# A change to a kernel

A Trainium2 kernel in raw Bass. Each change is traced through the code before it is run; then its result is given, and at the end why.

## The inputs

The reference program's inputs, by name, type and shape:

~~~text
x: float32 [2, 1024, 256]
ctx_768: float32 [2, 77, 192]
L0_xattn_Wq: float32 [256, 1024]
L0_xattn_Wk: float32 [192, 1024]
L0_xattn_Wv: float32 [192, 1024]
L0_xattn_Wo: float32 [1024, 256]
L0_xattn_bo: float32 [256]
L0_ffn_Ws1: float32 [256, 128]
L0_ffn_Ws2: float32 [128, 256]
L0_ffn_W1: float32 [8, 256, 128]
L0_ffn_W2: float32 [8, 128, 256]
L0_ffn_Wr: float32 [256, 8]
~~~

## The kernel

This version passes the check below. Parts that the changes do not touch are left out, as marked.

~~~python
from contextlib import ExitStack
import concourse.bass as bass
from concourse import mybir
from concourse.alu_op_type import AluOpType as ALU
F32 = mybir.dt.float32
F32R = mybir.dt.float32r
I32 = mybir.dt.int32
ACT = mybir.ActivationFunctionType
X = mybir.AxisListType.X
P = 128
EPS = 1e-5
def live(t, tiles):
    return not isinstance(t, int) or 0 <= t < tiles
def program(nc, x, x_t, ctx_t, wq_t, wk, wv, wo, bo, ws1, ws2, w1, w2, wr, out):
    B, TQ, D = x.shape
    TK = ctx_t.shape[1] // B
    DC = ctx_t.shape[0]
    H = wk.shape[1] // P
    E, _, FE = w1.shape
    DCH = D // P
    CP = DC // 2
    BK = B * TK
    HK = H * TK
    HALF = H // 2 * TK
    KC = -(-HK // P)
    KLAST = HK - (KC - 1) * P
    TILES = B * TQ // P
# ... lines 28 to 37 stand in the diff
            return ctx.enter_context(nc.sbuf_tensor(name, shape, dt))
        def psum(name, shape):
            return ctx.enter_context(nc.psum_tensor(name, shape, F32))
        def sem(name):
            return ctx.enter_context(nc.semaphore(name))
        ctx_sb = sb("ctx_sb", [CP, 2, BK])
        wk_sb = sb("wk_sb", [CP, 2, H * P])
        wv_sb = sb("wv_sb", [CP, 2, H * P])
        wqt_sb = sb("wqt_sb", [P, H, D])
        wq_mean = sb("wq_mean", [P, 2, H])
        wo_sb = sb("wo_sb", [P, H, D])
        kt_sb = sb("kt_sb", [P, H, BK])
        vt_sb = sb("vt_sb", [P, H, BK])
        a_hi = sb("a_hi", [P, DCH, B, HK], F32R)
# ... lines 52 to 67 stand in the diff
        pow_pos = sb("pow_pos", [P, TILES])
        x_sb = sb("x_sb", [P, TILES, D])
        xt_sb = sb("xt_sb", [P, DCH, B, TQ])
        xb_sb = sb("xb_sb", [P, 2, D])
        x1_sb = sb("x1_sb", [P, TILES, D])
        y_sb = sb("y_sb", [P, TILES, D])
# ... lines 74 to 81 stand in the diff
        bn1 = sb("bn1", [P, 2, 6])
        bn2 = sb("bn2", [P, 2, 6])
        mv1 = sb("mv1", [P, 2, 2])
        mv2 = sb("mv2", [P, 2, 2])
        var1 = sb("var1", [P, 2])
        rstd1 = sb("rstd1", [P, 2])
        var2 = sb("var2", [P, 2])
        row_max = sb("row_max", [P, 2, H])
        neg_max = sb("neg_max", [P, 2, H])
        sums = sb("sums", [P, 2, H])
        recip = sb("recip", [P, 2, H])
# ... lines 93 to 103 left out
        assert E == H and DCH * FE == D
        w1_sb = wqt_sb[:, :, :].rearrange("p e (c f) -> p e c f", c=DCH)
        w2_sb = wo_sb
# ... lines 107 to 111 left out
        xn = x_sb[:, 0, :]
        xnt = x_sb[:, 1, :].rearrange("p (c n) -> p c n", c=DCH)
        hr = xt_flat[:, 0:E * P].rearrange("p (e n) -> p e n", e=E)
        s_ps = psum("s_ps", [P, 4, 512])
        g_ps = psum("g_ps", [P, 1024])
        o_ps = psum("o_ps", [P, 512])
        f_ps = psum("f_ps", [P, 512])
        routed_banks = [s_ps[:, 2, :], s_ps[:, 3, :], o_ps[:, :], f_ps[:, :]]
        once_banks = [g_ps[:, 0:512], g_ps[:, 512:1024], o_ps[:, :], f_ps[:, :]]
        ctx_in, wk_in, wsr_in, wv_in, wo_in, bo_in = (sem(n) for n in ("ctx_in", "wk_in", "wsr_in", "wv_in", "wo_in", "bo_in"))
        ws2_in = sem("ws2_in")
        wq_in = [sem(f"wq_in{i}") for i in range(2)]
        xt_in = [sem(f"xt_in{i}") for i in range(4)]
        x_in = [sem(f"x_in{i}") for i in range(4)]
        u_out = [sem(f"u_out{b}") for b in range(B)]
        u_in = [sem(f"u_in{b}") for b in range(B)]
        y_out = sem("y_out")
        w12_in = sem("w12_in")
        const_ready = sem("const_ready")
        fill_ready = sem("fill_ready")
        wmean_ready = sem("wmean_ready")
        kt_ready = sem("kt_ready")
        kt_copied = sem("kt_copied")
        vt_ready = sem("vt_ready")
        vt_copied = sem("vt_copied")
        wqs = sem("wqs")
        wq_ready = sem("wq_ready")
# ... lines 139 to 149 stand in the diff
        s_ready = sem("s_ready")
        max_done, negmax_ready = sem("max_done"), sem("negmax_ready")
        exp_done = sem("exp_done")
# ... lines 153 to 175 stand in the diff
        y_pairs = y_sb[:, :, :].rearrange("p (n b) d -> p n b d", b=B)
        x_pairs = x_sb[:, :, :].rearrange("p (n b) d -> p n b d", b=B)
        NB = TQ // P
        GB = NB // 4
        def pairs(eng, first, last, step):
            with eng.Fori(first // 2, last // 2) as j:
                for par in range(2):
                    step(2 * j + par, par)
        def wait_apart(eng, semaphore, count):
            eng.wait_ge(const_ready, 4)
            eng.wait_ge(semaphore, count)
        block = ctx.enter_context(nc.Block())
# ... lines 188 to 199 stand in the diff
                                 xt_rows[:, c, :, i * GB * P:(i + 1) * GB * P]).then_inc(xt_in[i], 16)
# ... lines 201 to 221 stand in the diff
            def store(k):
                sp.wait_ge(y_ready, 2 * k + 2)
                sp.dma_start(out_rows[:, k, :, :], y_sb[:, bass.ds(2 * k, 2), :]).then_inc(y_out, 16)
            keep_x1(0)
            with sp.Fori(1, NB) as k:
                keep_x1(k)
                store(k - 1)
            store(NB - 1)
            sp.wait_ge(y_out, 16 * NB)
            sp.wait_ge(gs, GATE_STEPS)
            any_open = sp.value_load(flag[0:1, 0:1], min_val=0, max_val=1)
            with sp.If(any_open > 0):
                sp.dma_start(w1_sb[:, :, :, :].rearrange("p e c f -> p (e c) f"),
                             w1.rearrange("e (c p) f -> p (e c) f", p=P)).then_inc(w12_in, 16)
                sp.dma_start(w2_sb[:, :, :], w2.rearrange("e p d -> p e d")).then_inc(w12_in, 16)
                with sp.Fori(0, NB) as k:
                    sp.wait_ge(r_acc, 2 * k + 2)
                    sp.dma_start(out_rows[:, k, :, :], y_sb[:, bass.ds(2 * k, 2), :]).then_inc(r_out, 16)
# ... lines 240 to 251 stand in the diff
                        pe.wait_ge(bank_free, g + 1)
                    for h in (2 * g, 2 * g + 1):
                        for c in range(2):
                            mm = pe.matmul(s_ps[:, g, (h % 2) * BK:(h % 2 + 1) * BK], w[:, c, h * P:(h + 1) * P],
                                           ctx_sb[:, c, :], start=c == 0, stop=c == 1)
                    mm.then_inc(ready, 1)
            def make_a():
# ... lines 259 to 267 stand in the diff
                                       kt_sb[:, h, :], start=True, stop=True)
                    mm.then_inc(a_ready, 1)
            def make_u(b):
# ... lines 271 to 279 stand in the diff
                                       wo_sb[:, h, :], start=True, stop=True)
                    mm.then_inc(u_ready, 1)
            def three(out_ap, hi, lo, rhs_hi, rhs_lo, first, last):
                pe.matmul(out_ap, hi, rhs_hi, start=first, stop=False)
                pe.matmul(out_ap, lo, rhs_hi, start=False, stop=False)
                return pe.matmul(out_ap, hi, rhs_lo, start=False, stop=last)
            def scores(t, par):
                pe.wait_ge(xt_ready, t + 1)
# ... lines 288 to 364 stand in the diff
                step(t, t % 2)
            pe.wait_ge(gs, GATE_STEPS - 2)
            pe.matmul(o_ps[0:1, 0:1], gate_any[:, 0:1], mean_of[:, 0:1], start=True, stop=True).then_inc(gs, 1)
            pe.wait_ge(gs, GATE_STEPS)
            any_open = pe.value_load(flag[0:1, 0:1], min_val=0, max_val=1)
            with pe.If(any_open > 0):
                pe.wait_ge(w12_in, 32)
                with pe.Fori(0, TILES) as t:
                    pe.wait_ge(r_x, t + 1)
                    for c in range(DCH):
                        mm = pe.transpose(g_ps[:, c * P:(c + 1) * P], xn[:, c * P:(c + 1) * P], ident[:, :])
                    mm.then_inc(r_xt, 1)
                    pe.wait_ge(r_xtc, t + 1)
                    for e in range(E):
                        for c in range(DCH):
                            mm = pe.matmul(s_ps[:, e // 4, (e % 4) * P:(e % 4 + 1) * P], w1_sb[:, e, c, :], xnt[:, c, :],
                                           start=c == 0, stop=c == DCH - 1)
                    mm.then_inc(r_h, 1)
                    pe.wait_ge(r_hc, t + 1)
                    for e in range(E):
                        mm = pe.matmul(routed_banks[e // 2][:, (e % 2) * D:(e % 2 + 1) * D], hr[:, e, :], w2_sb[:, e, :],
                                       start=True, stop=True)
# ... lines 387 to 399 stand in the diff
                for h in range(half * H // 2, (half + 1) * H // 2):
                    e = act.activation(probs[:, par, h * TK:(h + 1) * TK],
                                       s_ps[:, 2 * par + half, (h - half * H // 2) * TK:(h - half * H // 2 + 1) * TK],
                                       ACT.Exp, bias=neg_max[:, par, h:h + 1], scale=rstd1[:, par:par + 1],
# ... lines 404 to 419 stand in the diff
                               ACT.Copy, scale=SCALE2).then_inc(kt_copied, 1)
            for h in range(H):
                act.wait_ge(a_ready, h + 1)
# ... lines 423 to 445 stand in the diff
                step(t, t % 2)
            act.wait_ge(gs, 2)
            act.activation(gap_e[:, :], gap_s[:, :], ACT.Exp).then_inc(gs, 1)
            act.wait_ge(gs, GATE_STEPS)
            any_open = act.value_load(flag[0:1, 0:1], min_val=0, max_val=1)
            with act.If(any_open > 0):
                with act.Fori(0, TILES) as t:
                    act.wait_ge(r_xt, t + 1)
                    act.activation(xnt, g_ps[:, 0:D].rearrange("p (c n) -> p c n", c=DCH), ACT.Copy).then_inc(r_xtc, 1)
                    act.wait_ge(r_h, t + 1)
                    for i in range(2):
                        a = act.activation(hr[:, 4 * i:4 * i + 4, :].rearrange("p e n -> p (e n)"), s_ps[:, i, :], ACT.Relu)
                    a.then_inc(r_relu, 1)
        @block.gpsimd
        def _(pool):
            def turned_x(t, par):
                if isinstance(t, int) and t % (2 * GB) == 0:
                    pool.wait_ge(xt_in[t // (2 * GB)], 32)
                if not isinstance(t, int) or t >= 2:
                    pool.wait_ge(s_ready, t - 1)
                src = xt_sb[:, :, par, bass.ds((t // 2) * P if isinstance(t, int) else block_col(t, par), P)]
                if isinstance(t, int) and t < 2:
# ... lines 468 to 472 left out
                pool.tensor_tensor(xt_lo[:, par, :, :], src, xt_hi[:, par, :, :].bitcast(F32), ALU.subtract).then_inc(xt_ready, 1)
            def block_col(t, par):
                return (t - par) * (P // 2)
            def rstd_x(t, par):
                pool.wait_ge(var1_done, t + 1)
                pool.tensor_tensor(rstd1[:, par:par + 1], var1[:, par:par + 1], pow_neg[:, :], ALU.pow).then_inc(rstd1_done, 1)
            def normalise(t, par, half):
                pool.wait_ge(recip_ready, 2 * t + half + 1)
                rows = probs[:, par, half * HALF:(half + 1) * HALF].rearrange("p (h k) -> p h k", k=TK)
                hs = slice(half * H // 2, (half + 1) * H // 2)
                pool.tensor_tensor(rows, rows, recip[:, par, hs].unsqueeze(2).broadcast_to([P, H // 2, TK]),
                                   ALU.mult).then_inc(probs_ready, 1)
            def step(t, par):
# ... lines 486 to 495 stand in the diff
            pool.wait_ge(const_ready, 3)
            pool.affine_select(out=ident[:, :], in_=ident[:, :], compare_op=ALU.not_equal, fill=1.0, base=0,
                               pattern=[[-1, P]], channel_multiplier=1).then_inc(const_ready, 1)
            turned_x(0, 0)
# ... lines 500 to 505 stand in the diff
                pool.wait_ge(xt_in[i], 32)
                pool.wait_ge(x_in[i], 32)
            step(0, 0)
            step(1, 1)
            pairs(pool, 2, TILES - 2, step)
            for t in range(TILES - 2, TILES):
                step(t, t % 2)
            pool.wait_ge(rvar2_done, TILES)
            pool.tensor_tensor(rstd2[:, :], rvar2[:, :], pow_pos[:, :], ALU.pow).then_inc(gs, 1)
        @block.vector
        def _(dve):
            def stats_x(t, par):
                dve.bn_stats(bn1[:, par, :], x_sb[:, t, :]).then_inc(bn1_done, 1)
            def aggregate_x(t, par):
                if isinstance(t, int):
                    dve.wait_ge(bn1_done, t + 1)
                dve.bn_aggr(mv1[:, par, :], bn1[:, par, :]).then_inc(mv1_done, 1)
            def variance_x(t, par):
                dve.wait_ge(mv1_done, t + 1)
                if not isinstance(t, int) or t >= 2:
                    dve.wait_ge(rstd1_done, t - 1)
                dve.tensor_scalar(var1[:, par:par + 1], mv1[:, par, 1:2], EPS, None, ALU.add).then_inc(var1_done, 1)
# ... lines 528 to 533 left out
            def variance_x1(t, par):
                dve.wait_ge(mv2_done, t + 1)
                dve.tensor_scalar(var2[:, par:par + 1], mv2[:, par, 1:2], EPS, None, ALU.add).then_inc(var2_done, 1)
            def rvar_x1(t, par):
                dve.wait_ge(var2_done, t + 1)
                dve.reciprocal(rvar2[:, bass.ds(t, 1)], var2[:, par:par + 1]).then_inc(rvar2_done, 1)
            def maxima(t, par):
                dve.wait_ge(s_ready, t + 1)
                dve.tensor_reduce(row_max[:, par, :].rearrange("p (i h) -> p i h", i=2),
                                  s_ps[:, 2 * par:2 * par + 2, 0:HALF].rearrange("p i (h k) -> p i h k", k=TK),
                                  X, ALU.max).then_inc(max_done, 1)
            def neg_maxima(t, par):
                dve.wait_ge(max_done, t + 1)
                dve.wait_ge(rstd1_done, t + 1)
                dve.tensor_scalar(neg_max[:, par, :], row_max[:, par, :], rstd1[:, par:par + 1], -1.0,
                                  ALU.mult, ALU.mult).then_inc(negmax_ready, 1)
            def reciprocals(t, par, half):
                dve.wait_ge(exp_done, 2 * t + half + 1)
# ... lines 552 to 565 stand in the diff
                if not isinstance(t, int) or t >= 2:
                    dve.wait_ge(x1_kept, 8 * (t - par))
                dve.tensor_tensor(x1_tr[:, par, :], o_ps[:, 0:D], xb_sb[:, par, :], ALU.add).then_inc(x1_ready, 1)
            def squares(t, par):
# ... lines 570 to 622 stand in the diff
                dve.tensor_reduce(wq_mean[:, 0, hs], wqt_sb[:, hs, :], X, ALU.add).then_inc(wqs, 1)
                dve.wait_ge(wqs, 2 * i + 1)
                dve.tensor_scalar(wq_mean[:, 1, hs], wq_mean[:, 0, hs], 1.0 / D, None, ALU.mult).then_inc(wqs, 1)
# ... lines 626 to 668 stand in the diff
            dve.tensor_tensor(gap_s[:, :], gap[:, :], rstd2[:, :], ALU.mult).then_inc(gs, 1)
            dve.wait_ge(gs, 3)
            dve.tensor_scalar(gap_d[:, :], gap_e[:, :], 1.0, None, ALU.add).then_inc(gs, 1)
            dve.wait_ge(gs, 4)
            dve.tensor_scalar(gate[:, :], gap_d[:, :], 1.0, None, ALU.is_le).then_inc(gs, 1)
            dve.wait_ge(gs, 5)
            dve.tensor_reduce(gate_any[:, :], gate[:, :], X, ALU.max).then_inc(gs, 1)
            dve.wait_ge(gs, 7)
            dve.tensor_scalar(flag[:, :], o_ps[0:1, 0:1], 0.0, None, ALU.is_gt).then_inc(gs, 1)
            dve.wait_ge(gs, GATE_STEPS)
            any_open = dve.value_load(flag[0:1, 0:1], min_val=0, max_val=1)
            with dve.If(any_open > 0):
                with dve.Fori(0, TILES) as t:
# ... lines 682 to 688 left out
                    dve.tensor_scalar(xn, x1_sb[:, t, :], r_mv[:, 0:1], rstd2[:, bass.ds(t, 1)],
                                      ALU.subtract, ALU.mult).then_inc(r_x, 1)
# ... lines 691 to 693 left out
                    for e in range(E):
                        acc = dve.scalar_tensor_tensor(
                            out=y_sb[:, t, :], in0=routed_banks[e // 2][:, (e % 2) * D:(e % 2 + 1) * D],
                            scalar=gate_e[:, e:e + 1], in1=y_sb[:, t, :], op0=ALU.mult, op1=ALU.add)
# ... lines 698 to 702 left out
def kernel(x, ctx_768, L0_xattn_Wq, L0_xattn_Wk, L0_xattn_Wv, L0_xattn_Wo, L0_xattn_bo,
# ... lines 704 to 709 left out
    arrays = {
# ... lines 711 to 714 left out
        "wk": L0_xattn_Wk, "wv": L0_xattn_Wv, "wo": L0_xattn_Wo, "bo": L0_xattn_bo,
        "ws1": L0_ffn_Ws1, "ws2": L0_ffn_Ws2, "w1": L0_ffn_W1, "w2": L0_ffn_W2, "wr": L0_ffn_Wr,
# ... lines 717 to 724 left out
~~~

## The check

Each version is built for the chip and then run in the instruction-level simulator with its race detector on. The run must end, and the outputs must be finite and agree with the reference within bounds. A version can fail by a data race, a semaphore race, a deadlock, NaN or inf, wrong values, a read of memory that it has not written, or a refusal by the build. The simulator fills memory that was never written with NaN and refuses most reads of bytes that still belong to an earlier tile. The race detector takes semaphore waits and drains, with what follows from them, as order. Queue order serves between TensorE's matmuls and transposes, except in the row-tile case below; on another engine it does not order a compute instruction's write after an earlier compute instruction's read, whatever the distance. It also counts as data races, when nothing orders them, two engines on one PSUM bank and 32-partition quadrant, reads included; two matmuls from different row tiles of one tiling mode into one bank and quadrant; and two Pool instructions in which different Q7 cores both read or both write the same 16 partitions, the cores being counted from each operand's start partition. A wait on an engine's compute instruction covers its earlier compute instructions. Most reads of SBUF or PSUM bytes last written under another tensor's name are refused, padding included.

## Change 1, to the kernel above

~~~diff
--- before.py
+++ after.py
@@ -28,10 +28,11 @@
     NL = FE + E
     SCALE2 = float(P) ** -0.5
     assert B == 2 and FE == P and TILES % 4 == 0 and HALF <= 512 and KC == 5 and DCH == 2
-    WFFN_STEPS = 5
     GATE_STEPS = 8
-    XO = KC * P
+    PB = (KC - 1) * P
+    XO = P
     HO = XO + D
+    assert PB == 512 and HO + P == 512
     u_rows = nc.dram_tensor("u_rows", (B, HK, D), F32, kind="Internal").ap()
     with ExitStack() as ctx:
         def sb(name, shape, dt=F32):
@@ -52,16 +53,12 @@
         a_lo = sb("a_lo", [P, DCH, B, HK], F32R)
         u_stage = sb("u_stage", [TK, B, H, D])
         u_sb = sb("u_sb", [P, B, KC, D])
-        u_hi = sb("u_hi", [P, B, KC, D], F32R)
-        u_lo = sb("u_lo", [P, B, KC, D], F32R)
+        u_hi = sb("u_hi", [P, B, KC - 1, D], F32R)
+        u_lo = sb("u_lo", [P, B, KC - 1, D], F32R)
         bo_sb = sb("bo_sb", [P, D])
         wsr_sb = sb("wsr_sb", [P, DCH, NL])
         wsr_c = sb("wsr_c", [P, DCH, NL])
-        wsr_hi = sb("wsr_hi", [P, DCH, NL], F32R)
-        wsr_lo = sb("wsr_lo", [P, DCH, NL], F32R)
         ws2_sb = sb("ws2_sb", [P, D])
-        ws2_hi = sb("ws2_hi", [P, D], F32R)
-        ws2_lo = sb("ws2_lo", [P, D], F32R)
         ident = sb("ident", [P, P])
         mean_of = sb("mean_of", [P, P])
         pow_neg = sb("pow_neg", [P, 1])
@@ -74,8 +71,9 @@
         xt_hi = sb("xt_hi", [P, 2, DCH, P], F32R)
         xt_lo = sb("xt_lo", [P, 2, DCH, P], F32R)
         probs = sb("probs", [P, 2, KC * P])
-        g_hi = sb("g_hi", [P, HO + P], F32R)
-        g_lo = sb("g_lo", [P, HO + P], F32R)
+        pt_hi = sb("pt_hi", [P, PB], F32R)
+        pt_lo = sb("pt_lo", [P, PB], F32R)
+        g_sb = sb("g_sb", [P, HO + P])
         x1_tr = sb("x1_tr", [P, 2, D])
         h_relu = sb("h_relu", [P, 2, FE])
         h2 = sb("h2", [P, 2, FE])
@@ -139,11 +137,11 @@
         a_ready = sem("a_ready")
         ahi_ready = sem("ahi_ready")
         alo_ready = sem("alo_ready")
-        wffn = sem("wffn")
+        wsr_ready = sem("wsr_ready")
         u_ready = sem("u_ready")
-        u_staged = sem("u_staged")
-        uhi_ready = sem("uhi_ready")
-        ulo_ready = sem("ulo_ready")
+        u_staged = [sem(f"u_staged{b}") for b in range(B)]
+        uhi_ready = [sem(f"uhi_ready{b}") for b in range(B)]
+        ulo_ready = [sem(f"ulo_ready{b}") for b in range(B)]
         bn1_done, mv1_done, var1_done = sem("bn1_done"), sem("mv1_done"), sem("var1_done")
         rstd1_done = sem("rstd1_done")
         xthi_first, xthi_done, xt_ready = sem("xthi_first"), sem("xthi_done"), sem("xt_ready")
@@ -153,23 +151,23 @@
         recip_ready = sem("recip_ready")
         probs_ready = sem("probs_ready")
         xb_ready = sem("xb_ready")
+        pt_done, g_done = sem("pt_done"), sem("g_done")
+        pthi_ready, ptlo_ready = sem("pthi_ready"), sem("ptlo_ready")
         g_ready = sem("g_ready")
-        ghi_ready, glo_ready = sem("ghi_ready"), sem("glo_ready")
         o_ready = sem("o_ready")
         x1_ready = sem("x1_ready")
         x1_kept = sem("x1_kept")
         bn2_done, mv2_done, var2_done, rvar2_done = (sem(n) for n in ("bn2_done", "mv2_done", "var2_done", "rvar2_done"))
-        hl_ready = sem("hl_ready")
+        f_ready = sem("f_ready")
         relu_done, h2_ready = sem("relu_done"), sem("h2_ready")
         top_done, logits_done = sem("top_done"), sem("logits_done")
-        ffn_ready = sem("ffn_ready")
         y_ready = sem("y_ready")
         gs = sem("gs")
         r_x, r_xt, r_xtc, r_h, r_hc, r_y, r_relu, r_acc, r_out, r_dve = (sem(n) for n in ("r_x", "r_xt", "r_xtc", "r_h", "r_hc", "r_y", "r_relu", "r_acc", "r_out", "r_dve"))
-        def second_bank(t):
+        def g_columns(t):
             if not isinstance(t, int):
-                return 512, HO + P
-            return (512 if t < TILES else XO if t == TILES else HO), (XO if t == 0 else HO if t == 1 else HO + P)
+                return 0, HO + P
+            return (0 if t < TILES else XO if t == TILES else HO), (XO if t == 0 else HO if t == 1 else HO + P)
         x_rows = x.rearrange("b (n p) d -> p n b d", p=P)
         out_rows = out.rearrange("b (n p) d -> p n b d", p=P)
         xt_rows = x_t.rearrange("(c p) (b n) -> p c b n", p=P, b=B)
@@ -188,12 +186,12 @@
         @block.sync
         def _(sp):
             sp.dma_start(ctx_sb[:, :, :], ctx_t.rearrange("(c p) n -> p c n", p=CP)).then_inc(ctx_in, 16)
+            sp.dma_start(wv_sb[:, :, :], wv.rearrange("(c p) n -> p c n", p=CP)).then_inc(wv_in, 16)
+            sp.dma_start(wo_sb[:, :, :], wo.rearrange("(h p) d -> p h d", p=P)).then_inc(wo_in, 16)
             sp.dma_start(wk_sb[:, :, :], wk.rearrange("(c p) n -> p c n", p=CP)).then_inc(wk_in, 16)
             for i in range(2):
                 sp.dma_start(wqt_sb[:, i * H // 2:(i + 1) * H // 2, :],
                              wq_t.rearrange("(h p) d -> p h d", p=P)[:, i * H // 2:(i + 1) * H // 2, :]).then_inc(wq_in[i], 16)
-            sp.dma_start(wsr_sb[:, :, 0:FE], ws1.rearrange("(c p) f -> p c f", p=P)).then_inc(wsr_in, 16)
-            sp.dma_start(wsr_sb[:, :, FE:NL], wr.rearrange("(c p) e -> p c e", p=P)).then_inc(wsr_in, 16)
             def load_x(i):
                 for c in range(DCH):
                     sp.dma_start(xt_sb[:, c, :, i * GB * P:(i + 1) * GB * P],
@@ -201,21 +199,20 @@
                 for b in range(B):
                     sp.dma_start(x_pairs[:, i * GB:(i + 1) * GB, b, :], x_rows[:, i * GB:(i + 1) * GB, b, :]).then_inc(x_in[i], 16)
             load_x(0)
-            sp.dma_start(wv_sb[:, :, :], wv.rearrange("(c p) n -> p c n", p=CP)).then_inc(wv_in, 16)
-            sp.dma_start(wo_sb[:, :, :], wo.rearrange("(h p) d -> p h d", p=P)).then_inc(wo_in, 16)
+            sp.dma_start(wsr_sb[:, :, 0:FE], ws1.rearrange("(c p) f -> p c f", p=P)).then_inc(wsr_in, 16)
+            sp.dma_start(wsr_sb[:, :, FE:NL], wr.rearrange("(c p) e -> p c e", p=P)).then_inc(wsr_in, 16)
             sp.dma_start(ws2_sb[:, :], ws2).then_inc(ws2_in, 16)
             sp.dma_start(bo_sb[:, :], bo.rearrange("(a d) -> a d", a=1).broadcast_to([P, D])).then_inc(bo_in, 16)
             for b in range(B):
-                sp.wait_ge(u_staged, 4 * (b + 1))
+                sp.wait_ge(u_staged[b], H // 2)
                 sp.dma_start(u_rows[b].rearrange("(h k) d -> k h d", k=TK), u_stage[:, b, :, :]).then_inc(u_out[b], 16)
+                if b == 0:
+                    for i in range(1, 4):
+                        load_x(i)
                 sp.wait_ge(u_out[b], 16)
                 sp.dma_start(u_sb[:, b, 0:KC - 1, :],
                              u_rows[b, 0:(KC - 1) * P, :].rearrange("(c p) d -> p c d", p=P)).then_inc(u_in[b], 16)
                 sp.dma_start(u_sb[0:KLAST, b, KC - 1, :], u_rows[b, (KC - 1) * P:HK, :]).then_inc(u_in[b], 16)
-                if b == 0:
-                    load_x(1)
-            load_x(2)
-            load_x(3)
             def keep_x1(k):
                 sp.wait_ge(x1_ready, 2 * k + 2)
                 sp.dma_start(x1_sb[:, bass.ds(2 * k, 2), :], x1_tr[:, :, :]).then_inc(x1_kept, 16)
@@ -240,12 +237,6 @@
                 sp.wait_ge(r_out, 16 * NB)
         @block.tensor
         def _(pe):
-            def mean_weights():
-                pe.wait_ge(wsr_in, 32)
-                pe.wait_ge(fill_ready, 1)
-                for c in range(DCH):
-                    mm = pe.matmul(f_ps[:, 0:NL], mean_of[:, :], wsr_sb[:, c, :], start=c == 0, stop=c == DCH - 1)
-                mm.then_inc(wmean_ready, 1)
             def context_rows(w, ready, bank_free):
                 for g in range(H // 2):
                     if bank_free is not None:
@@ -259,9 +250,9 @@
                 for h in range(H):
                     pe.wait_ge(kt_copied, h // 2 + 1)
                     pe.wait_ge(wq_ready, h // (H // 2) + 1)
-                    if h == 3:
-                        pe.wait_ge(wffn, 1)
-                    if h >= 4:
+                    if h < 4:
+                        pe.wait_ge(u_staged[0], h + 1)
+                    else:
                         pe.wait_ge(alo_ready, h - 3)
                     for c in range(DCH):
                         mm = pe.matmul(once_banks[h % 4][:, c * BK:(c + 1) * BK], wqt_sb[:, h, c * P:(c + 1) * P],
@@ -271,9 +262,8 @@
                 for g in range(H // 2):
                     if b == 0:
                         pe.wait_ge(vt_copied, g + 1)
+                    else:
                         pe.wait_ge(alo_ready, H - 3 + g)
-                    else:
-                        pe.wait_ge(u_staged, g + 1)
                     for i in range(2):
                         h = 2 * g + i
                         mm = pe.matmul(once_banks[g][0:TK, i * D:(i + 1) * D], vt_sb[:, h, b * TK:(b + 1) * TK],
@@ -288,77 +278,85 @@
                 if not isinstance(t, int) or t >= 2:
                     pe.wait_ge(exp_done, 2 * t - 2)
                 for half in range(2):
+                    if isinstance(t, int) and t == 0:
+                        pe.wait_ge(alo_ready, (half + 1) * H // 2)
                     for c in range(DCH):
                         cols = slice(half * HALF, (half + 1) * HALF)
                         mm = three(s_ps[:, 2 * par + half, 0:HALF], xt_hi[:, par, c, :], xt_lo[:, par, c, :],
                                    a_hi[:, c, par, cols], a_lo[:, c, par, cols], c == 0, c == DCH - 1)
                 mm.then_inc(s_ready, 1)
-            def step(t, par):
-                if not isinstance(t, int) or t >= 1:
-                    pe.wait_ge(glo_ready, 2 * t)
-                mm = None
+            def transposes(t, par):
                 if live(t, TILES):
                     pe.wait_ge(probs_ready, 2 * t + 1)
                     for c in range(KC):
                         if (c + 1) * P > HALF and c * P <= HALF:
                             pe.wait_ge(probs_ready, 2 * t + 2)
-                        mm = pe.transpose(g_ps[:, c * P:(c + 1) * P], probs[:, par, c * P:(c + 1) * P], ident[:, :])
-                        if (c + 1) * P == 512:
-                            mm.then_inc(g_ready, 1)
+                        to = g_ps[:, c * P:(c + 1) * P]
+                        mm = pe.transpose(to, probs[:, par, c * P:(c + 1) * P], ident[:, :])
+                        if c == KC - 2:
+                            mm.then_inc(pt_done, 1)
+                if live(t - 2, TILES):
+                    pe.wait_ge(h2_ready, t - 1)
+                    mm = pe.transpose(g_ps[:, PB + HO:PB + HO + P], h2[:, par, :], ident[:, :])
                 if live(t - 1, TILES):
                     pe.wait_ge(x1_ready, t)
                     for c in range(DCH):
-                        mm = pe.transpose(g_ps[:, XO + c * P:XO + (c + 1) * P],
+                        mm = pe.transpose(g_ps[:, PB + XO + c * P:PB + XO + (c + 1) * P],
                                           x1_tr[:, 1 - par, c * P:(c + 1) * P], ident[:, :])
+                mm.then_inc(g_done, 1)
+            def ffn(t, par):
+                pe.wait_ge(g_ready, t + 1)
+                if not isinstance(t, int) or t >= 2:
+                    pe.wait_ge(logits_done, t - 1)
+                if not isinstance(t, int) or t >= 3:
+                    pe.wait_ge(y_ready, t - 2)
                 if live(t - 2, TILES):
-                    pe.wait_ge(h2_ready, t - 1)
-                    mm = pe.transpose(g_ps[:, HO:HO + P], h2[:, par, :], ident[:, :])
-                mm.then_inc(g_ready, 1 if live(t, TILES) else 2)
+                    mm = pe.matmul(f_ps[:, 0:D], g_sb[:, HO:HO + P], ws2_sb[:, :], start=True, stop=True)
+                if live(t - 1, TILES):
+                    for c in range(DCH):
+                        mm = pe.matmul(f_ps[:, D:D + NL], g_sb[:, XO + c * P:XO + (c + 1) * P], wsr_c[:, c, :],
+                                       start=c == 0, stop=c == DCH - 1)
+                mm.then_inc(f_ready, 1)
+            def attention(t, par):
+                if isinstance(t, int) and t < 2:
+                    pe.wait_ge(uhi_ready[t], 1)
+                    pe.wait_ge(ulo_ready[t], 1)
+                pe.wait_ge(ptlo_ready, t + 1)
+                for c in range(KC - 1):
+                    three(o_ps[:, 0:D], pt_hi[:, c * P:(c + 1) * P], pt_lo[:, c * P:(c + 1) * P],
+                          u_hi[:, par, c, :], u_lo[:, par, c, :], c == 0, False)
+                pe.wait_ge(g_ready, t + 1)
+                pe.matmul(o_ps[:, 0:D], g_sb[0:KLAST, 0:P], u_sb[0:KLAST, par, KC - 1, :],
+                          start=False, stop=True).then_inc(o_ready, 1)
+            def step(t, par):
+                transposes(t, par)
                 if live(t + 2, TILES):
                     scores(t + 2, par)
+                if live(t - 1, TILES + 1):
+                    ffn(t, par)
                 if live(t, TILES):
-                    if isinstance(t, int) and t < 2:
-                        pe.wait_ge(uhi_ready, t + 1)
-                        pe.wait_ge(ulo_ready, t + 1)
-                    pe.wait_ge(glo_ready, 2 * t + 1)
-                    for c in range(KC):
-                        if (c + 1) * P > 512:
-                            pe.wait_ge(glo_ready, 2 * t + 2)
-                        k = P if c < KC - 1 else KLAST
-                        mm = three(o_ps[:, 0:D], g_hi[0:k, c * P:(c + 1) * P], g_lo[0:k, c * P:(c + 1) * P],
-                                   u_hi[0:k, par, c, :], u_lo[0:k, par, c, :], c == 0, c == KC - 1)
-                    mm.then_inc(o_ready, 1)
-                else:
-                    pe.wait_ge(glo_ready, 2 * t + 2)
-                if live(t - 2, TILES):
-                    pe.wait_ge(logits_done, t - 1)
-                    if not isinstance(t, int) or t >= 3:
-                        pe.wait_ge(y_ready, t - 2)
-                    three(f_ps[:, 0:D], g_hi[:, HO:HO + P], g_lo[:, HO:HO + P],
-                          ws2_hi[:, :], ws2_lo[:, :], True, True).then_inc(ffn_ready, 1)
-                if live(t - 1, TILES):
-                    for c in range(DCH):
-                        cols = slice(XO + c * P, XO + (c + 1) * P)
-                        mm = three(f_ps[:, D:D + NL], g_hi[:, cols], g_lo[:, cols],
-                                   wsr_hi[:, c, :], wsr_lo[:, c, :], c == 0, c == DCH - 1)
-                    mm.then_inc(hl_ready, 1)
-            mean_weights()
+                    attention(t, par)
             pe.wait_ge(ctx_in, 16)
-            pe.wait_ge(wk_in, 16)
-            context_rows(wk_sb, kt_ready, None)
-            make_a()
             pe.wait_ge(wv_in, 16)
-            context_rows(wv_sb, vt_ready, kt_copied)
+            context_rows(wv_sb, vt_ready, None)
             pe.wait_ge(wo_in, 16)
             make_u(0)
-            pe.wait_ge(vt_copied, H // 2)
+            pe.wait_ge(wk_in, 16)
+            context_rows(wk_sb, kt_ready, vt_copied)
+            make_a()
             scores(0, 0)
+            make_u(1)
             scores(1, 1)
-            make_u(1)
+            pe.wait_ge(u_staged[1], H // 2)
             pe.wait_ge(const_ready, 4)
-            pe.wait_ge(u_staged, H)
-            pe.wait_ge(wffn, WFFN_STEPS)
+            pe.wait_ge(wsr_in, 32)
+            pe.wait_ge(fill_ready, 2)
+            for c in range(DCH):
+                mm = pe.matmul(f_ps[:, 0:NL], mean_of[:, :], wsr_sb[:, c, :], start=c == 0, stop=c == DCH - 1)
+            mm.then_inc(wmean_ready, 1)
             step(0, 0)
+            pe.wait_ge(wsr_ready, 1)
+            pe.wait_ge(ws2_in, 16)
             step(1, 1)
             pairs(pe, 2, TILES - 2, step)
             for t in range(TILES - 2, TILES + 2):
@@ -387,13 +385,13 @@
                     mm.then_inc(r_y, 1)
         @block.scalar
         def _(act):
-            def hi_of_transposes(t, par):
+            def copy_transposes(t, par):
                 if live(t, TILES):
-                    act.wait_ge(g_ready, 2 * t + 1)
-                    act.activation(g_hi[:, 0:512], g_ps[:, 0:512], ACT.Copy).then_inc(ghi_ready, 1)
-                act.wait_ge(g_ready, 2 * t + 2)
-                lo, hi = second_bank(t)
-                act.activation(g_hi[:, lo:hi], g_ps[:, lo:hi], ACT.Copy).then_inc(ghi_ready, 1 if live(t, TILES) else 2)
+                    act.wait_ge(pt_done, t + 1)
+                    act.activation(pt_hi[:, :], g_ps[:, 0:PB], ACT.Copy).then_inc(pthi_ready, 1)
+                act.wait_ge(g_done, t + 1)
+                lo, hi = g_columns(t)
+                act.activation(g_sb[:, lo:hi], g_ps[:, PB + lo:PB + hi], ACT.Copy).then_inc(g_ready, 1)
             def exps(t, par, half):
                 if half == 0:
                     act.wait_ge(negmax_ready, t + 1)
@@ -404,16 +402,25 @@
                                        accum_out=sums[:, par, h:h + 1])
                 e.then_inc(exp_done, 1)
             def relu(t, par):
-                act.wait_ge(hl_ready, t + 1)
+                act.wait_ge(f_ready, t + 1)
                 act.activation(h_relu[:, par, :], f_ps[:, D:D + FE], ACT.Relu).then_inc(relu_done, 1)
             def step(t, par):
-                hi_of_transposes(t, par)
+                copy_transposes(t, par)
+                if isinstance(t, int) and t == 0:
+                    exps(1, 1, 0)
                 if live(t + 1, TILES):
                     exps(t + 1, 1 - par, 1)
+                if live(t - 1, TILES):
+                    relu(t - 1, 1 - par)
                 if live(t + 2, TILES):
                     exps(t + 2, par, 0)
-                if live(t - 1, TILES):
-                    relu(t - 1, 1 - par)
+            def hi_of_u(b):
+                act.wait_ge(u_in[b], 32)
+                act.activation(u_hi[:, b, :, :], u_sb[:, b, 0:KC - 1, :], ACT.Copy).then_inc(uhi_ready[b], 1)
+            for g in range(H // 2):
+                act.wait_ge(u_ready, g + 1)
+                act.activation(u_stage[:, 0, 2 * g:2 * g + 2, :].rearrange("p h d -> p (h d)"),
+                               once_banks[g][0:TK, 0:2 * D], ACT.Copy).then_inc(u_staged[0], 1)
             for g in range(H // 2):
                 act.wait_ge(kt_ready, g + 1)
                 act.activation(kt_sb[:, 2 * g:2 * g + 2, :].rearrange("p h n -> p (h n)"), s_ps[:, g, 0:2 * BK],
@@ -423,23 +430,11 @@
                 act.activation(a_hi[:, :, :, h * TK:(h + 1) * TK],
                                once_banks[h % 4][:, 0:DCH * BK].rearrange("p (c b k) -> p c b k", c=DCH, b=B),
                                ACT.Copy).then_inc(ahi_ready, 1)
-            def stage_u(b):
-                for g in range(H // 2):
-                    act.wait_ge(u_ready, b * H // 2 + g + 1)
-                    act.activation(u_stage[:, b, 2 * g:2 * g + 2, :].rearrange("p h d -> p (h d)"),
-                                   once_banks[g][0:TK, 0:2 * D], ACT.Copy).then_inc(u_staged, 1)
-            def hi_of_u(b):
-                act.wait_ge(u_in[b], 32)
-                act.activation(u_hi[:, b, 0:KC - 1, :], u_sb[:, b, 0:KC - 1, :], ACT.Copy)
-                act.activation(u_hi[0:KLAST, b, KC - 1, :], u_sb[0:KLAST, b, KC - 1, :], ACT.Copy).then_inc(uhi_ready, 1)
-            stage_u(0)
+            hi_of_u(0)
             exps(0, 0, 0)
-            stage_u(1)
             exps(0, 0, 1)
-            exps(1, 1, 0)
-            hi_of_u(0)
+            step(0, 0)
             hi_of_u(1)
-            step(0, 0)
             step(1, 1)
             pairs(act, 2, TILES - 2, step)
             for t in range(TILES - 2, TILES + 2):
@@ -486,10 +481,10 @@
                 normalise(t, par, 0)
                 if live(t + 2, TILES):
                     turned_x(t + 2, par)
-                pool.tensor_tensor(xb_sb[:, par, :], x_sb[:, t, :], bo_sb[:, :], ALU.add).then_inc(xb_ready, 1)
                 if not isinstance(t, int) or 1 <= t < TILES - 1:
                     rstd_x(t + 1, 1 - par)
                 normalise(t, par, 1)
+                pool.tensor_tensor(xb_sb[:, par, :], x_sb[:, t, :], bo_sb[:, :], ALU.add).then_inc(xb_ready, 1)
             pool.memset(ident[:, :], 0.0).then_inc(const_ready, 1)
             pool.memset(pow_neg[:, :], -0.5).then_inc(const_ready, 1)
             pool.memset(pow_pos[:, :], 0.5).then_inc(const_ready, 1)
@@ -500,6 +495,9 @@
             turned_x(1, 1)
             rstd_x(0, 0)
             rstd_x(1, 1)
+            pool.wait_ge(uhi_ready[0], 1)
+            pool.tensor_tensor(u_lo[:, 0, :, :], u_sb[:, 0, 0:KC - 1, :], u_hi[:, 0, :, :].bitcast(F32),
+                               ALU.subtract).then_inc(ulo_ready[0], 1)
             pool.wait_ge(bo_in, 16)
             pool.wait_ge(x_in[0], 32)
             for i in range(1, 4):
@@ -552,14 +550,9 @@
                 hs = slice(half * H // 2, (half + 1) * H // 2)
                 dve.reciprocal(recip[:, par, hs], sums[:, par, hs]).then_inc(recip_ready, 1)
             def lo_of_transposes(t, par):
-                if live(t, TILES):
-                    dve.wait_ge(ghi_ready, 2 * t + 1)
-                    dve.tensor_tensor(g_lo[:, 0:512], g_ps[:, 0:512], g_hi[:, 0:512].bitcast(F32),
-                                      ALU.subtract).then_inc(glo_ready, 1)
-                dve.wait_ge(ghi_ready, 2 * t + 2)
-                lo, hi = second_bank(t)
-                dve.tensor_tensor(g_lo[:, lo:hi], g_ps[:, lo:hi], g_hi[:, lo:hi].bitcast(F32),
-                                  ALU.subtract).then_inc(glo_ready, 1 if live(t, TILES) else 2)
+                dve.wait_ge(pthi_ready, t + 1)
+                dve.tensor_tensor(pt_lo[:, :], g_ps[:, 0:PB], pt_hi[:, :].bitcast(F32),
+                                  ALU.subtract).then_inc(ptlo_ready, 1)
             def attended(t, par):
                 dve.wait_ge(o_ready, t + 1)
                 dve.wait_ge(xb_ready, t + 1)
@@ -570,53 +563,53 @@
                 dve.wait_ge(relu_done, t + 1)
                 dve.tensor_tensor(h2[:, par, :], h_relu[:, par, :], h_relu[:, par, :], ALU.mult).then_inc(h2_ready, 1)
             def top_logits(t, par):
-                wait_apart(dve, hl_ready, t + 1)
+                wait_apart(dve, f_ready, t + 1)
                 dve.max(top8[:, par, :], f_ps[:, D + FE:D + NL]).then_inc(top_done, 1)
                 dve.tensor_copy(logits[:, t, :], f_ps[:, D + FE:D + NL]).then_inc(logits_done, 1)
                 dve.wait_ge(top_done, t + 1)
                 dve.tensor_tensor(gap[:, bass.ds(t, 1)], top8[:, par, 1:2], top8[:, par, 0:1], ALU.subtract)
             def result(t, par):
-                dve.wait_ge(ffn_ready, t + 1)
+                dve.wait_ge(f_ready, t + 2)
                 dve.wait_ge(rvar2_done, t + 1)
                 dve.wait_ge(x1_kept, 8 * (t - par) + 16)
                 dve.scalar_tensor_tensor(out=y_sb[:, t, :], in0=f_ps[:, 0:D], scalar=rvar2[:, bass.ds(t, 1)],
                                          in1=x1_sb[:, t, :], op0=ALU.mult, op1=ALU.add).then_inc(y_ready, 1)
             def step(t, par):
-                if live(t + 1, TILES):
-                    reciprocals(t + 1, 1 - par, 0)
-                if live(t + 2, TILES):
-                    stats_x(t + 2, par)
+                if live(t, TILES):
+                    lo_of_transposes(t, par)
                 if live(t - 1, TILES):
                     stats_x1(t - 1, 1 - par)
+                if live(t + 2, TILES):
+                    aggregate_x(t + 2, par)
                 if live(t - 1, TILES):
                     aggregate_x1(t - 1, 1 - par)
                 if live(t + 2, TILES):
-                    aggregate_x(t + 2, par)
-                if live(t - 1, TILES):
-                    variance_x1(t - 1, 1 - par)
-                if live(t + 2, TILES):
                     variance_x(t + 2, par)
-                if live(t - 1, TILES):
-                    rvar_x1(t - 1, 1 - par)
-                lo_of_transposes(t, par)
-                if live(t + 2, TILES):
                     maxima(t + 2, par)
+                if isinstance(t, int) and t == 0:
+                    reciprocals(1, 1, 0)
                 if live(t + 1, TILES):
                     reciprocals(t + 1, 1 - par, 1)
                 if live(t + 2, TILES):
                     neg_maxima(t + 2, par)
-                if live(t, TILES):
-                    attended(t, par)
                 if live(t - 1, TILES):
+                    variance_x1(t - 1, 1 - par)
                     squares(t - 1, 1 - par)
+                    rvar_x1(t - 1, 1 - par)
                     top_logits(t - 1, 1 - par)
                 if live(t - 2, TILES):
                     result(t - 2, par)
+                if live(t + 3, TILES):
+                    stats_x(t + 3, 1 - par)
+                if live(t, TILES):
+                    attended(t, par)
+                if live(t + 2, TILES):
+                    reciprocals(t + 2, par, 0)
             dve.memset(mean_of[:, :], 1.0 / D).then_inc(fill_ready, 1)
             dve.memset(probs[:, :, HK:KC * P], 0.0).then_inc(fill_ready, 1)
-            dve.wait_ge(wmean_ready, 1)
-            dve.tensor_tensor(wsr_c[:, :, :], wsr_sb[:, :, :],
-                              f_ps[:, 0:NL].unsqueeze(1).broadcast_to([P, DCH, NL]), ALU.subtract).then_inc(wffn, 1)
+            for g in range(H // 2):
+                dve.wait_ge(vt_ready, g + 1)
+                dve.tensor_copy(vt_sb[:, 2 * g:2 * g + 2, :].rearrange("p h n -> p (h n)"), s_ps[:, g, 0:2 * BK]).then_inc(vt_copied, 1)
             for i in range(2):
                 hs = slice(i * H // 2, (i + 1) * H // 2)
                 dve.wait_ge(wq_in[i], 16)
@@ -626,43 +619,39 @@
                 dve.wait_ge(wqs, 2 * i + 2)
                 dve.tensor_tensor(wqt_sb[:, hs, :], wqt_sb[:, hs, :],
                                   wq_mean[:, 1, hs].unsqueeze(2).broadcast_to([P, H // 2, D]), ALU.subtract).then_inc(wq_ready, 1)
+            dve.wait_ge(x_in[0], 32)
+            for t in range(3):
+                stats_x(t, t % 2)
+                if t < 2:
+                    aggregate_x(t, t)
+                    variance_x(t, t)
             for h in range(H):
                 dve.wait_ge(ahi_ready, h + 1)
                 at = (slice(None), slice(None), slice(None), slice(h * TK, (h + 1) * TK))
                 dve.tensor_tensor(a_lo[at], once_banks[h % 4][:, 0:DCH * BK].rearrange("p (c b k) -> p c b k", c=DCH, b=B),
                                   a_hi[at].bitcast(F32), ALU.subtract).then_inc(alo_ready, 1)
+            maxima(0, 0)
+            neg_maxima(0, 0)
             for g in range(H // 2):
-                dve.wait_ge(vt_ready, g + 1)
-                dve.tensor_copy(vt_sb[:, 2 * g:2 * g + 2, :].rearrange("p h n -> p (h n)"), s_ps[:, g, 0:2 * BK]).then_inc(vt_copied, 1)
-            dve.wait_ge(x_in[0], 32)
-            for t in range(2):
-                stats_x(t, t)
-                aggregate_x(t, t)
-                variance_x(t, t)
-            dve.wait_ge(wffn, 1)
-            dve.tensor_copy(wsr_hi[:, :, :], wsr_c[:, :, :]).then_inc(wffn, 1)
-            dve.wait_ge(ws2_in, 16)
-            dve.tensor_copy(ws2_hi[:, :], ws2_sb[:, :]).then_inc(wffn, 1)
-            dve.wait_ge(wffn, 3)
-            dve.tensor_tensor(wsr_lo[:, :, :], wsr_c[:, :, :], wsr_hi[:, :, :].bitcast(F32), ALU.subtract).then_inc(wffn, 1)
-            dve.tensor_tensor(ws2_lo[:, :], ws2_sb[:, :], ws2_hi[:, :].bitcast(F32), ALU.subtract).then_inc(wffn, 1)
-            for t in range(2):
-                maxima(t, t)
-                neg_maxima(t, t)
-            for half in range(2):
-                reciprocals(0, 0, half)
-            for b in range(B):
-                dve.wait_ge(uhi_ready, b + 1)
-                dve.tensor_tensor(u_lo[:, b, 0:KC - 1, :], u_sb[:, b, 0:KC - 1, :],
-                                  u_hi[:, b, 0:KC - 1, :].bitcast(F32), ALU.subtract)
-                dve.tensor_tensor(u_lo[0:KLAST, b, KC - 1, :], u_sb[0:KLAST, b, KC - 1, :],
-                                  u_hi[0:KLAST, b, KC - 1, :].bitcast(F32), ALU.subtract).then_inc(ulo_ready, 1)
+                dve.wait_ge(u_ready, H // 2 + g + 1)
+                dve.tensor_copy(u_stage[:, 1, 2 * g:2 * g + 2, :].rearrange("p h d -> p (h d)"),
+                                once_banks[g][0:TK, 0:2 * D]).then_inc(u_staged[1], 1)
+                if g >= 2:
+                    reciprocals(0, 0, g - 2)
+            maxima(1, 1)
+            neg_maxima(1, 1)
+            dve.wait_ge(wmean_ready, 1)
+            dve.tensor_tensor(wsr_c[:, :, :], wsr_sb[:, :, :],
+                              f_ps[:, 0:NL].unsqueeze(1).broadcast_to([P, DCH, NL]), ALU.subtract).then_inc(wsr_ready, 1)
             for i in range(1, 4):
                 dve.wait_ge(x_in[i], 32)
             step(0, 0)
+            dve.wait_ge(uhi_ready[1], 1)
+            dve.tensor_tensor(u_lo[:, 1, :, :], u_sb[:, 1, 0:KC - 1, :], u_hi[:, 1, :, :].bitcast(F32),
+                              ALU.subtract).then_inc(ulo_ready[1], 1)
             step(1, 1)
-            pairs(dve, 2, TILES - 2, step)
-            for t in range(TILES - 2, TILES + 2):
+            pairs(dve, 2, TILES - 4, step)
+            for t in range(TILES - 4, TILES + 2):
                 step(t, t % 2)
             dve.wait_ge(gs, 1)
             dve.wait_ge(y_ready, TILES)
~~~

### Trace

1. Hunks in order.
- Constants: PB=512, XO=128, HO=384; `WFFN_STEPS` goes.
- u_hi/u_lo shrink to KC-1 chunks; wsr and ws2 hi/lo go.
- g_hi/g_lo become pt_hi, pt_lo, g_sb.
- Semaphores: wsr_ready, per-b u_staged/uhi_ready/ulo_ready, pt_done, g_done, pthi_ready, ptlo_ready, f_ready.
- SP: wv and wo first, wsr later, `load_x(1..3)` after the first u store.
- PE: v and u(0) before k and a; `mean_weights` late; step split into transposes, ffn, attention.
- ACT: copies to pt_hi and g_sb, new prologue order.
- Pool: xb after the second normalise, u_lo[0].
- DVE: new step order, `stats_x(t + 3`, u_stage[1], u_lo[1], pairs to TILES-4.

2. once_banks has 4 entries for g up to H//2, and H=8. KC=5 puts HK in 513..640. D=256 and NL=136, so f_ps uses 392 of 512 columns. Transposes 0..3 fill g_ps bank 0; chunk 4, x1 and h2 fill bank 1 at 512, 640 and 896. `g_columns`: t=0 copies 0:128, t=1 0:384, middle 0:512, t=TILES 128:512, TILES+1 384:512. Each matches what `transposes` wrote: x1 from t=1, h2 from t=2, no probs from TILES. The last `mm` at TILES+1 is the h2 transpose, so g_done still counts. SBUF use shrinks.

3. g_ps reuse. Does transposes(t) overwrite bank 0 under a reader? attention(t-1) waited `ptlo_ready, t`, which follows DVE's read, itself after `pthi_ready`. Bank 1 has only ACT as reader; PE waited `g_ready, t`. At t=0 PE waited `u_staged[1], H // 2`. ACT and DVE never share bank 0 at once. At the tail, ffn's g_ready wait covers steps without attention.

4. pt_hi, pt_lo, g_sb rewritten while PE reads? The writers wait pt_done or g_done of step t, DVE for pt_lo through pthi_ready, which PE issues after attention(t-1) and ffn(t-1). The Trainium skill says matmuls start and complete in program order, so these reads are over. DVE's read of pt_hi is ordered through ptlo_ready.

5. f_ps. ffn runs for t=1..TILES+1, one f_ready each, so f_ready=t after step t. relu(t-1) and top_logits(t-1) wait t; result(t-2) waits t. Do ACT and DVE read the bank together, which the skill counts as a collision? In DVE's step `squares(t - 1` waits `relu_done` before top_logits and result, so relu is over. The next ffn(t+1) waits logits_done t, y_ready t-1 and, in transposes, h2_ready t. At t=1 `wsr_ready` guards the mean's bank. The second start=True in the bank clears bits, not data, and the first group is already complete.

6. Attention's last chunk mixes fp32 g_sb/u_sb into a group opened by F32R matmuls. Both operands are fp32, rows 0:KLAST, same row tile start; start=False adds where the bits are set. u_sb's last rows arrive under u_in 32, seen through uhi_ready. Pad columns of probs are zeroed and PE waits `fill_ready, 2`. Every g_sb row read has been written.

7. PE prologue. v fills s_ps; DVE copies; make_u(0) uses fresh once_banks; k rewrites bank g after `vt_copied, g + 1`. make_a h<4 waits u_staged[0] h+1, which frees bank h; h=4 waits alo 1, h=7 waits 4. scores(0) waits alo 4, then 8; kt_copied 4 was met at h=6, so s_ps is free. make_u(1) g=0 waits alo 5 (h=4 was the last user of bank 0), g=3 waits 8. The mean matmul follows u_staged[1]=4. All banks close.

8. Prologue deadlock? ACT: u staging, kt, a_hi, hi_of_u(0), exps(0), step 0. SP stores u(0) after u_staged[0]=4 from ACT. DVE: vt, wq, stats, alo, maxima(0), u_stage[1], with reciprocals(0) at g=2,3 after exps(0), which need negmax 1 only. rstd1_done 1 comes from Pool before its uhi_ready[0] wait. maxima(1) needs scores(1), after make_u(1), which needs no staging from DVE beyond alo. Then wmean, wsr_c. No cycle.

9. Step 0: DVE maxima(2) needs scores(2), Pool turned_x(2) after normalise(0,0). reciprocals(1,1,0) waits exp_done 3 from ACT's `exps(1, 1, 0)`. neg_maxima(2) waits rstd1_done 3: Pool step 1 after normalise(1,0), fed by recip 3 just issued, with var1_done 3 earlier. The closing reciprocals(2,0,0) waits exps(2,0), whose negmax 3 is out. ACT's hi_of_u(1) follows, then DVE u_lo[1]; PE attention(1) waits both. Middle step t: every wait points to an earlier step or an earlier place, except neg_maxima(t+2)'s on rstd1_done t+3, which comes from Pool step t+1, fed by recip and var1_done issued earlier. Last: `live` drops scores, stats and exps in step with their waiters.

10. xb moved: xb(t) overwrites what attended(t-2) read. normalise(t,1) waits recip from DVE step t-1, issued after attended(t-2). Closed. attended(t) itself waits xb_ready t+1, whose feeding reciprocals(t,1) lie one DVE step earlier.

11. bn1: stats_x(t+3) rewrites the slot of aggregate_x(t+1), and variance_x(t+1) waited its mv1_done. For looped t aggregate_x has no wait of its own; stats is now a whole step earlier, with attended, reciprocals, lo_of_transposes and stats_x1 between. Whether stats_x1 waits x1_ready is on a left-out line. Loop bound TILES-5+3 = TILES-2 is in range; int steps wait.

12. stats_x(2) runs after x_in[0] only. Group 0 holds 2*GB tiles, so tile 2 is inside if GB≥2; GB=1 would read an unloaded tile. The inputs give x as [2, 1024, 256], so TQ is 1024 and GB is 2.

13. Other reuse: probs(t+2) is written after ACT's g_done wait; recip and sums through probs_ready; row_max through negmax and exp_done to s_ready; var2 by result's rvar2_done wait. Each of the new semaphores has one incrementing engine, u_staged being split per b between ACT and DVE.

14. No certain fault appears. The riskiest accesses are f_ps shared by ACT and DVE, closed by `relu_done` before top_logits, and stats_x(2) on x_in[0], which holds unless GB is 1. The forecast is a pass.

Verdict before the run: it passes the check (chance of passing: 80 in 100).

### Result

The version passed the check.

## Why change 1 passed

A near version failed with a data race:

~~~text
RaceCondition: Single-core race (core 0)
READ(a_hi) without proper synchronization with prior op WRITE(a_hi) which is Activation instruction #13, but this READ is only synchronized with Activation instructions through #12.
Prior Instruction I-691 : ACT Activation wait:S[a_ready]>=5 out=[dt.float32r@a_hi_set+308:[[2464, 128], [616, 4], [1, 77]]] in=[dt.float32@g_ps_set:[[1024, 128], [1, 308]], 0, 1, 0] func=ActivationFunctionType.Copy  update:S[ahi_ready]++1
[cut]
~~~

From that version to this one:

~~~diff
--- before.py
+++ after.py
@@ -279,4 +279,6 @@
                     pe.wait_ge(exp_done, 2 * t - 2)
                 for half in range(2):
+                    if isinstance(t, int) and t == 0:
+                        pe.wait_ge(alo_ready, (half + 1) * H // 2)
                     for c in range(DCH):
                         cols = slice(half * HALF, (half + 1) * HALF)
@@ -344,5 +346,4 @@
             make_a()
             scores(0, 0)
-            pe.wait_ge(kt_copied, H // 2)
             make_u(1)
             scores(1, 1)
~~~

The easiest place to break is `scores(0, 0)`, which now follows `make_a()` directly. Its second half reads `a_hi` and `a_lo` columns for heads 4 to 7. `make_a()` itself waits at most for `alo_ready` 4 (`h - 3` at h=7), so it orders heads 0 to 3 only. The deciding line is `pe.wait_ge(alo_ready, (half + 1) * H // 2)`: 4 before the first half, 8 before the second. DVE raises `alo_ready` for head h only after `ahi_ready, h + 1`, so 8 covers ACT's `a_hi` writes as well as DVE's `a_lo` writes.

The near version lacks that wait. Its message names ACT instruction #13, `wait:S[a_ready]>=5`, writing `a_hi` from offset 308 in runs of 77. That is head 4, since 4 × 77 = 308, which is also `HALF`. ACT's count agrees: four `u_stage` copies, four `kt_sb` copies, then the fifth `a_hi` copy. "Through #12" is head 3, the limit that `alo_ready` 4 gives. The reader is not printed; it is likely the second half of `scores(0, 0)`.

The rule comes from the check and the message: a read on another engine than the write's needs a wait that covers the write. The Trainium skill likewise says that engines synchronise only through semaphores. The near version's effect on a chip: not run.

The trace in hindsight. Step 7 decides it: "scores(0) waits alo 4, then 8" is the protection whose absence the near version shows, and its recount holds (h=7 waits 4, `make_u(1)` waits 5 to 8). Step 14 ranks `f_ps` and `stats_x(2)` as the riskiest, while the near version broke at `a_hi`.

Step 11 rests partly on a left-out line, the wait inside `stats_x1`; step 12 rests on TQ, which the inputs give as 1024. The pass settles both for the simulator at the checked shape: the loop's `aggregate_x` raised no race, and tile 2 was loaded, so GB was not 1 there. It settles nothing for another TQ or for the chip.

To carry over. When a prologue is reordered so that a consumer directly follows its producer loop, compute the highest semaphore value which that loop itself has waited for, and check that the consumer waits for the rest before it reads the last slices.
